# A change to a kernel

A Trainium2 kernel in raw Bass. Each change is traced through the code before it is run; then its result is given, and at the end why.

## The inputs

The reference program's inputs, by name, type and shape:

~~~text
x: float32 [16, 128, 1024]
ctx_4096: float32 [16, 128, 1024]
L0_xattn_Wq: float32 [1024, 1024]
L0_xattn_bq: float32 [1024]
L0_xattn_Wk: float32 [1024, 256]
L0_xattn_bk: float32 [256]
L0_xattn_Wv: float32 [1024, 256]
L0_xattn_bv: float32 [256]
L0_xattn_Wo: float32 [1024, 1024]
L0_xattn_bo: float32 [1024]
L0_ffn_kernel: bool [1024, 1024]
L0_ffn_scale: float32 []
~~~

## The kernel

This version passes the check below. Parts that the changes do not touch are left out, as marked.

~~~python
import concourse.bass as bass
from concourse import mybir
F32 = mybir.dt.float32
F32R = mybir.dt.float32r
F16 = mybir.dt.float16
U8 = mybir.dt.uint8
ALU = mybir.AluOpType
ACT = mybir.ActivationFunctionType
AX = mybir.AxisListType.X
P = 128
N_BATCH = 16
D = 1024
KC = D // P
BLK = 512
N_BLK = N_BATCH * P // BLK
TPB = BLK // P
HD = 32
NKV = 8
G = 4
KV = NKV * HD
HI, LO = 0, 1
EPS = 1e-5
SOFTMAX_SCALE = float(HD) ** -0.5
# ... lines 24 to 27 left out
WRING = 3
CRING = 4
XRING = 4
KB = 1024
def wait(engine, semaphore, count):
    if isinstance(count, int) and count <= 0:
        return
    engine.wait_ge(semaphore, count)
def attention_ffn(nc, x, ctx_t, wq, bq, wkv, bk, bv, wo, bo, ffn_w, ffn_scale, out):
    base = (nc.sbuf_base + 31) // 32 * 32
    R_KV = base
    R_Q = R_KV + 32 * KB
    R_A1 = R_Q + 64 * KB
    R_A0 = R_A1 + 32 * KB
    R_W = R_A0 + 32 * KB
    R_C = R_W + WRING * 4 * KB
    R_O = R_C + CRING * 2 * KB
    R_S = R_O + 8 * KB
    R_END = R_S + 9 * KB
    def at(name, shape, dtype, offset):
        return nc.alloc_sbuf_tensor_at(name, shape, dtype, offset=offset)
    cursor = [R_END]
    def const(name, shape, dtype):
        size = 4
        for s in shape[1:]:
            size *= s
        t = at(name, shape, dtype, cursor[0])
# ... lines 55 to 61 stand in the diff
    x_raw = [at(f"x_raw{i}", [P, D], F32, R_W + i * 4 * KB if i < WRING else R_S + 4 * KB)
             for i in range(XRING)]
    proj = [at(f"proj{i}", [P, TPB, 2, P], F32R, R_O + i * 4 * KB) for i in range(2)]
    v_out = at("v_out", [P, TPB, KV], F32, R_S)
    wo_lo4 = at("wo_lo4", [P, KC // 2, 2, D], F32R, R_KV)
    wo_hi4 = at("wo_hi4", [P, KC // 2, 2, D], F32R, R_Q)
# ... lines 68 to 81 stand in the diff
    ffn_sign = const("ffn_sign", [P, KC], F32)
    bq_s = const("bq_s", [P, KC], F32)
    bk_s = const("bk_s", [P, 2], F32)
# ... lines 85 to 87 left out
    scale_d = const("scale_d", [P, 1], F32)
    minus_half = const("minus_half", [P, 1], F32)
    eps_s = const("eps_s", [P, 1], F32)
    st = const("st", [P, 2, 6], F32)
# ... lines 92 to 95 left out
    nb = [const(f"nb{i}", [P, G], F32) for i in range(2)]
    sums = [const(f"sums{i}", [P, G], F32) for i in range(2)]
    rsum = [const(f"rsum{i}", [P, G], F32) for i in range(2)]
# ... lines 99 to 105 stand in the diff
    S = {n: nc.alloc_semaphore(n) for n in (
        "const_loaded", "const_made", "c_loaded0", "c_loaded1", "c_loaded2", "c_loaded3",
        "wkv_loaded0", "wkv_loaded1", "wkv_loaded2",
# ... lines 109 to 124 left out
     x2t_ready, ffn_done, out_ready) = (S[n] for n in (
         "const_loaded", "const_made", "wkv_hi", "wkv_ready", "c_hi", "c_ready", "c_used",
         "kv_done", "k_hi", "kv_evac", "k_stored", "v_stored", "wq_hi", "wq_ready", "ln_step",
         "ln_var", "ln_ve", "ln_rstd", "xn_ready", "xt_done", "xt_hi", "xt_ready", "q_done",
         "q_hi", "q_evac", "wo_hi", "wo_ready", "ffn_loaded", "ffn_ready", "kd_zeroed",
         "qk_done", "max_done", "neg_max_ready", "exp_done", "rsum_ready", "prob_ready",
# ... lines 131 to 136 left out
    wo_loaded = [S["wo_loaded0"], S["wo_loaded1"]]
    q_stored = [S["q_stored0"], S["q_stored1"]]
    kd_loaded = [S["kd_loaded0"], S["kd_loaded1"]]
    qv_loaded = [S["qv_loaded0"], S["qv_loaded1"]]
    x_in_loaded = [S["x_in_loaded0"], S["x_in_loaded1"]]
    out_stored = [S["out_stored0"], S["out_stored1"]]
    N_CONST_DMA = 5
    N_TILE = N_BATCH
    block = nc.Block()
    def wo_chunk(kk, part):
        half = wo_lo4 if kk < KC // 2 else wo_hi4
        return half[:, kk % (KC // 2), part, :]
    def act_of(n):
        return act[(n + 1) % 2]
    with block:
        @block.sync
        def _(sp):
            def load_c(n, k):
                wait(sp, c_ready, KC * n + k + 1 - CRING)
                sp.dma_start(c_raw[k % CRING][:, :],
                             ctx_t[k * P:(k + 1) * P, bass.ds(n * BLK, BLK)]).then_inc(c_loaded[k % CRING], 16)
            def store_kv(n):
# ... lines 159 to 168 left out
            for k in range(KC):
                load_c(0, k)
                wait(sp, wkv_ready, k + 1 - WRING)
                sp.dma_start(w_raw[k % WRING][:, 0:2 * KV],
                             wkv[k * P:(k + 1) * P, :]).then_inc(wkv_loaded[k % WRING], 16)
                if k == 1:
                    sp.dma_start(bq_s[:, :], bq).then_inc(const_loaded, 16)
                    sp.dma_start(bk_s[:, :], bk).then_inc(const_loaded, 16)
# ... lines 177 to 183 stand in the diff
            def load_x(i):
# ... lines 185 to 197 stand in the diff
                    q_d[n * TPB:(n + 1) * TPB, :, m, :, :].rearrange("b p h t -> p b (h t)"),
# ... lines 199 to 213 stand in the diff
                    store_q(n, m)
                    if m % 2 == 0 and n < N_BLK - 2:
                        load_x(4 * (n + 2) + m // 2)
                    if n == N_BLK - 1 and m == 1:
# ... lines 218 to 259 stand in the diff
        def _(pool):
            pool.memset(ident[:, :], 0.0).then_inc(const_made, 1)
            pool.memset(ffn_sign[:, :], 1.0).then_inc(const_made, 1)
            pool.memset(minus_half[:, :], -0.5).then_inc(const_made, 1)
            pool.memset(eps_s[:, :], EPS).then_inc(const_made, 1)
            pool.wait_ge(const_made, 4)
# ... lines 266 to 272 left out
            def load_wq(k):
                if k < WRING:
                    pool.wait_ge(wkv_ready, KC)
                else:
                    pool.wait_ge(wq_ready, k - WRING + 1)
                pool.dma_start(w_raw[k % WRING][:, :], wq[k * P:(k + 1) * P, :]).then_inc(wq_loaded[k % WRING], 16)
            for k in range(WRING - 1):
                load_wq(k)
            for k in range(KC):
# ... lines 282 to 313 stand in the diff
            load_wo(0)
            load_wo(1)
            for i in range(5, N_TILE):
# ... lines 317 to 319 left out
            pool.wait_ge(q_done, NKV * (N_BLK - 1))
            pool.memset(kd[:, :, :, :].rearrange("p a b c -> p (a b c)").bitcast(F32), 0.0).then_inc(kd_zeroed, 1)
# ... lines 322 to 339 stand in the diff
                inv_std(N_TILE + 2 * i, 0)
            inv_std(N_TILE + N_BATCH - 1, 1)
        @block.scalar
        def _(sc):
            def c_split(n, k):
                wait(sc, c_loaded[k % CRING], 16 * (2 * n + k // CRING + 1))
                if k < KC - 1:
                    wait(sc, c_used, (KC - 1) * (n - 1) + k + 1)
                else:
                    wait(sc, kv_done, 6 * n)
                sc.activation(act[0][:, k, HI, :], c_raw[k % CRING][:, :], ACT.Copy).then_inc(c_hi, 1)
            def k_evac(n):
                for j in range(2):
                    wait(sc, kv_done, 6 * n + j + 1)
                    wait(sc, k_stored, 8 * 16 * n)
                    sc.activation(proj[j][:, :, HI, :], bank[j][:, :].rearrange("p (b t) -> p b t", b=TPB),
                                  ACT.Identity, bias=bk_s[:, j:j + 1]).then_inc(k_hi, 1)
            for k in range(KC):
                c_split(0, k)
                sc.wait_ge(wkv_loaded[k % WRING], 16 * (k // WRING + 1))
                sc.activation(wkv_s[:, k, HI, :], w_raw[k % WRING][:, 0:2 * KV], ACT.Copy).then_inc(wkv_hi, 1)
            sc.wait_ge(const_loaded, 16 * N_CONST_DMA)
            def kv_block(n):
                for k in range(2):
                    c_split(n, k)
                k_evac(n - 1)
# ... lines 366 to 374 stand in the diff
                    wait(sc, xt_done, 2 * i + r + 1)
# ... lines 376 to 392 stand in the diff
                wait(sc, neg_max_ready, NKV * b + u + 1)
                wait(sc, tp_done, NKV * b + u - 1)
                for g in range(G):
                    last = sc.activation(pr[par][:, g, :], score[par][:, g * P:(g + 1) * P], ACT.Exp,
                                         bias=nb[par][:, g:g + 1], scale=SOFTMAX_SCALE,
                                         accum_out=sums[par][:, g:g + 1])
                last.then_inc(exp_done, 1)
            def pt_evac(b, u):
                wait(sc, tp_done, NKV * b + u + 1)
                wait(sc, pv_done, 2 * (b - 1) + u // 4 + 1)
                sc.activation(pt[:, u, :], prob_t[u % 2][:, :], ACT.Copy).then_inc(pt_ready, 1)
            def y_evac(b, half):
                wait(sc, pv_done, 2 * b + half + 1)
                wait(sc, o_done, 2 * b)
                sc.activation(yt[:, 4 * half:4 * half + 4, HI, :],
                              y_bank[:, :].rearrange("p (g q) -> p g q", g=G), ACT.Copy).then_inc(y_hi, 1)
            def x2t_evac(b, par, r):
                wait(sc, x2t_done, 2 * b + r + 1)
# ... lines 411 to 443 stand in the diff
                wait(dve, c_hi, KC * n + k + 1)
                dve.tensor_tensor(act[0][:, k, LO, :], c_raw[k % CRING][:, :], act[0][:, k, HI, :].bitcast(F32),
                                  ALU.subtract).then_inc(c_ready, 1)
            def kv_out(n):
# ... lines 448 to 464 left out
            def kv_block(n):
                for k in range(2):
                    c_split(n, k)
                kv_out(n - 1)
# ... lines 469 to 475 stand in the diff
                for h in range(2):
                    last = dve.bn_stats(st[:, h, :], src[:, h * 512:(h + 1) * 512])
                last.then_inc(ln_step, 1)
            def ln_settle(i):
                wait(dve, ln_step, i + 1)
# ... lines 481 to 486 left out
            def x_stats(i):
                wait(dve, x_loaded[i % XRING], 16 * (i // XRING + 1))
                ln_stats(i, x_raw[i % XRING])
                ln_settle(i)
                ln_aggregate(i % 2)
            def x_norm(i):
                ln_norm(i, i % 2, x_raw[i % XRING][:, :], x_raw[i % XRING][:, :], xn_ready)
            def xt_out(i):
                n, t = i // TPB, i % TPB
                for r in range(2):
                    wait(dve, xt_hi, 2 * i + r + 1)
                    dst = act_of(n)
                    dve.tensor_tensor(dst[:, 4 * r:4 * r + 4, LO, t * P:(t + 1) * P],
# ... lines 500 to 528 stand in the diff
                dve.tensor_reduce(mx[u % 2][:, :], score[u % 2][:, :].rearrange("p (g k) -> p g k", g=G),
                                  AX, ALU.max).then_inc(max_done, 1)
            def neg_max(b, u):
                wait(dve, max_done, NKV * b + u + 1)
                dve.tensor_scalar(nb[u % 2][:, :], mx[u % 2][:, :], -SOFTMAX_SCALE, None,
                                  ALU.mult).then_inc(neg_max_ready, 1)
            def recip(b, u):
                wait(dve, exp_done, NKV * b + u + 1)
                dve.reciprocal(rsum[u % 2][:, :], sums[u % 2][:, :]).then_inc(rsum_ready, 1)
            def normalise(b, u):
                wait(dve, rsum_ready, NKV * b + u + 1)
                for g in range(G):
                    last = dve.tensor_scalar(pr[u % 2][:, g, :], pr[u % 2][:, g, :],
                                             rsum[u % 2][:, g:g + 1], None, ALU.mult)
                last.then_inc(prob_ready, 1)
            def y_out(b, half):
                wait(dve, y_hi, 2 * b + half + 1)
                dst = yt[:, 4 * half:4 * half + 4, :, :]
                dve.tensor_tensor(dst[:, :, LO, :], y_bank[:, :].rearrange("p (g q) -> p g q", g=G),
                                  dst[:, :, HI, :].bitcast(F32), ALU.subtract).then_inc(y_ready, 1)
            def x2_out(b, i, par, h):
# ... lines 550 to 620 stand in the diff
                wait(pe, c_ready, KC * n + k + 1)
                if first_block:
                    wait(pe, wkv_ready, k + 1)
                a = act[0]
                for g in range(6):
                    if k == 0:
                        wait(pe, kv_evac, 6 * (n - 1) + g + 1)
                    for p, (w_part, a_part) in enumerate(((HI, HI), (HI, LO), (LO, HI))):
                        start, stop = k == 0 and p == 0, k == KC - 1 and p == 2
                        if g < 2:
                            last = pe.matmul(bank[g][:, :], wkv_s[:, k, w_part, g * P:(g + 1) * P],
                                             a[:, k, a_part, :], start=start, stop=stop)
                        else:
                            last = pe.matmul(bank[g][:, 0:KV], a[:, k, w_part, (g - 2) * P:(g - 1) * P],
                                             wkv_s[:, k, a_part, KV:2 * KV], start=start, stop=stop)
                    if k == KC - 1:
# ... lines 637 to 647 stand in the diff
                    wait(pe, xt_ready, 2 * (i - 1) + r + 1)
                    for k in range(4):
                        c = 4 * r + k
# ... lines 651 to 683 stand in the diff
                wait(pe, pt_ready, NKV * b + u - 1)
                for g in range(G):
                    last = pe.transpose(prob_t[u % 2][:, g * P:(g + 1) * P], pr[u % 2][:, g, :], ident[:, :])
                last.then_inc(tp_done, 1)
# ... lines 688 to 760 stand in the diff
            with pe.Fori(2, N_BATCH // 2) as i:
                step(2 * i, i, 0, True, True, True)
# ... lines 763 to 792 left out
~~~

## The check

Each version is built for the chip and then run in the instruction-level simulator with its race detector on. The run must end, and the outputs must be finite and agree with the reference within bounds. A version can fail by a data race, a semaphore race, a deadlock, NaN or inf, wrong values, a read of memory that it has not written, or a refusal by the build. The simulator fills memory that was never written with NaN and refuses most reads of bytes that still belong to an earlier tile. The race detector takes semaphore waits and drains, with what follows from them, as order. Queue order serves between TensorE's matmuls and transposes, except in the row-tile case below; on another engine it does not order a compute instruction's write after an earlier compute instruction's read, whatever the distance. It also counts as data races, when nothing orders them, two engines on one PSUM bank and 32-partition quadrant, reads included; two matmuls from different row tiles of one tiling mode into one bank and quadrant; and two Pool instructions in which different Q7 cores both read or both write the same 16 partitions, the cores being counted from each operand's start partition. A wait on an engine's compute instruction covers its earlier compute instructions. Most reads of SBUF or PSUM bytes last written under another tensor's name are refused, padding included.

## Change 1, to the kernel above

~~~diff
--- before.py
+++ after.py
@@ -55,7 +55,7 @@
         cursor[0] += (size + 31) // 32 * 32
         return t
     wkv_s = at("wkv_s", [P, KC, 2, 2 * KV], F32R, R_KV)
-    wq_s = at("wq_s", [P, KC, 2, D], F32R, R_Q)
+    wq_s = at("wq_s", [P, NKV, KC, 2, P], F32R, R_Q)
     act = [at(f"act{i}", [P, KC, 2, BLK], F32R, r) for i, r in ((0, R_A0), (1, R_A1))]
     w_raw = [at(f"w_raw{i}", [P, D], F32, R_W + i * 4 * KB) for i in range(WRING)]
     c_raw = [at(f"c_raw{i}", [P, BLK], F32, R_C + i * 2 * KB) for i in range(CRING)]
@@ -68,14 +68,15 @@
     ffn_s = at("ffn_s", [P, KC, D], F16, R_Q + 32 * KB)
     x_in = [at(f"x_in{i}", [P, D], F32, R_Q + (48 + 4 * i) * KB) for i in range(2)]
     x2 = [at(f"x2_{i}", [P, D], F32, R_Q + (56 + 4 * i) * KB) for i in range(2)]
-    kd = at("kd", [P, NKV, 2, G * P], F32R, R_A1)
-    pr = [at(f"pr{i}", [P, G, P], F32, R_A0 + i * 2 * KB) for i in range(2)]
-    pt = at("pt", [P, NKV, G * P], F32, R_A0 + 4 * KB)
-    yt = at("yt", [P, KC, 2, P], F32R, R_A0 + 20 * KB)
-    xn2 = at("xn2", [P, D], F32, R_A0 + 28 * KB)
-    xnt = [at(f"xnt{i}", [P, 2, KC, P], F16, R_W + i * 4 * KB) for i in range(2)]
-    wo_raw = [at(f"wo_raw{i}", [P, D], F32, R_C + i * 4 * KB) for i in range(2)]
-    ffn_raw = at("ffn_raw", [P, KC, D], U8, R_C)
+    kd = at("kd", [P, NKV, 2, 2 * P], F32R, R_A1)
+    ffn_raw = at("ffn_raw", [P, KC, D], U8, R_A1 + 24 * KB)
+    wo_raw = [at(f"wo_raw{i}", [P, D], F32, r) for i, r in enumerate(
+        (R_C, R_C + 4 * KB, R_A1 + 16 * KB, R_A1 + 20 * KB))]
+    yt = at("yt", [P, KC, 2, P], F32R, R_A0)
+    xn2 = at("xn2", [P, D], F32, R_A0 + 8 * KB)
+    xnt = [at(f"xnt{i}", [P, 2, KC, P], F16, R_A0 + (12 + 4 * i) * KB) for i in range(2)]
+    pr = [at(f"pr{i}", [P, G, P], F32, R_W + i * 2 * KB) for i in range(2)]
+    pt = at("pt", [P, NKV, G * P], F32, R_W + 4 * KB)
     q_s = [at("q_s0", [P, NKV, 2, P], F32R, R_S), at("q_s1", [P, NKV, 2, P], F32R, R_O)]
     v_s = [at("v_s0", [P, KV], F32, R_S + 8 * KB), const("v_s1", [P, KV], F32)]
     ident = const("ident", [P, P], F32)
@@ -99,7 +100,10 @@
     assert cursor[0] <= nc.sbuf_usable_end, (cursor[0], nc.sbuf_usable_end)
     bank = [nc.alloc_psum_tensor(f"bank{i}", [P, 512], F32) for i in range(8)]
     score, prob_t, x_t = bank[4:6], bank[6:8], bank[6:8]
-    y_bank, xt3 = bank[2], bank[3]
+    y_bank = bank[2]
+    o_bank = [bank[0], bank[1]]
+    x2t_bank = [bank[0], bank[2]]
+    ffn_bank = [bank[3], bank[1]]
     q_d = nc.dram_tensor("q_d", [N_BATCH, P, NKV, 2, P], F32)
     k_d = nc.dram_tensor("k_d", [N_BATCH, HD, NKV, 2, P], F32)
     v_d = nc.dram_tensor("v_d", [N_BATCH, P, KV], F32)
@@ -177,7 +181,7 @@
                     sp.dma_start(bv_s[:, :], bv.partition_broadcast(P)).then_inc(const_loaded, 16)
                     sp.dma_start(bo_s[:, :], bo.partition_broadcast(P)).then_inc(const_loaded, 16)
                     sp.dma_start(scale_s[:, :], ffn_scale.partition_broadcast(P)).then_inc(const_loaded, 16)
-            with sp.Fori(1, N_BLK) as n:
+            with sp.Fori(1, N_BLK - 1) as n:
                 for k in range(KC):
                     load_c(n, k)
                 store_kv(n - 1)
@@ -185,13 +189,16 @@
                 wait(sp, xt_done, 2 * (i - XRING + 1))
                 sp.dma_start(x_raw[i % XRING][:, :],
                              x[i * P:(i + 1) * P, :]).then_inc(x_loaded[i % XRING], 16)
+            for k in range(4):
+                load_c(N_BLK - 1, k)
+            store_kv(N_BLK - 2)
             wait(sp, wq_ready, KC)
-            for i in range(3):
+            for i in range(XRING):
+                load_x(i)
+                load_c(N_BLK - 1, 4 + i)
+            for i in range(XRING, 2 * XRING):
                 load_x(i)
             store_kv(N_BLK - 1)
-            wait(sp, v_stored, 16 * N_BLK)
-            for i in range(3, 2 * XRING):
-                load_x(i)
             def store_q(n, m):
                 wait(sp, q_evac, NKV * n + m + 1)
                 sp.dma_start(
@@ -199,15 +206,22 @@
                     proj[m % 2][:, :, :, :].rearrange("p b h t -> p b (h t)").bitcast(F32),
                 ).then_inc(q_stored[m % 2], 16)
             def load_kd(b, half):
-                for g in range(G):
-                    sp.dma_start(
-                        kd[g * HD:(g + 1) * HD, 4 * half:4 * half + 4, :, g * P:(g + 1) * P]
-                        .rearrange("p c h t -> p (c h) t").bitcast(F32),
-                        k_d[b, :, 4 * half:4 * half + 4, :, :].rearrange("d c h t -> d (c h) t"),
-                    ).then_inc(kd_loaded[half], 16)
+                for e in range(2):
+                    for part in range(2):
+                        row = (2 * e + part) * HD
+                        sp.dma_start(
+                            kd[row:row + HD, 4 * half:4 * half + 4, :, e * P:(e + 1) * P]
+                            .rearrange("p c h t -> p (c h) t").bitcast(F32),
+                            k_d[b, :, 4 * half:4 * half + 4, :, :].rearrange("d c h t -> d (c h) t"),
+                        ).then_inc(kd_loaded[half], 16)
             def load_qv(b, par):
-                sp.dma_start(q_s[par][:, :, :, :].rearrange("p c h t -> p (c h t)").bitcast(F32),
-                             q_d[b].rearrange("p c h t -> p (c h t)")).then_inc(qv_loaded[par], 16)
+                for e in range(2):
+                    for part in range(2):
+                        row = (2 * e + part) * HD
+                        for pair in range(2):
+                            g = 2 * pair + e
+                            sp.dma_start(q_s[par][row:row + HD, :, pair, :].bitcast(F32),
+                                         q_d[b, g * HD:(g + 1) * HD, :, part, :]).then_inc(qv_loaded[par], 16)
                 sp.dma_start(v_s[par][:, :], v_d[b]).then_inc(qv_loaded[par], 16)
             for n in range(N_BLK):
                 for m in range(NKV):
@@ -218,42 +232,42 @@
                         wait(sp, k_stored, 8 * 16 * N_BLK)
                         wait(sp, q_stored[0], 16 * 4)
                         wait(sp, q_stored[1], 16 * 4)
+                        wait(sp, v_stored, 16 * N_BLK)
+                        wait(sp, xt_done, 2 * N_TILE)
                         wait(sp, kd_zeroed, 1)
-                        wait(sp, xt_done, 2 * N_TILE)
                         load_kd(0, 0)
+                        load_qv(0, 0)
                         load_kd(0, 1)
-                        load_qv(0, 0)
             wait(sp, q_stored[0], 16 * 4 * N_BLK)
             wait(sp, q_stored[1], 16 * 4 * N_BLK)
             wait(sp, q_done, NKV * N_BLK)
-            def step(b, i, par, attn, tail2):
+            def step(b, i, par, attn, more, t3):
                 if attn:
                     wait(sp, x2_ready, 2 * (b - 2) + 2)
                     sp.dma_start(x_in[par][:, :], x[bass.ds(b * P, P), :]).then_inc(x_in_loaded[par], 16)
-                if attn != "last":
-                    if attn:
-                        wait(sp, pv_done, 2 * b)
-                        load_qv(b + 1, 1 - par)
-                        wait(sp, qk_done, NKV * b + 4)
-                        load_kd(b + 1, 0)
-                if tail2:
-                    wait(sp, out_ready, 2 * (b - 2) + 2)
-                    sp.dma_start(out[bass.ds((b - 2) * P, P), :], x2[par][:, :]).then_inc(out_stored[par], 16)
-                if attn and attn != "last":
+                if t3:
+                    wait(sp, out_ready, 2 * (b - 3) + 2)
+                    sp.dma_start(out[bass.ds((b - 3) * P, P), :], x2[1 - par][:, :]).then_inc(out_stored[1 - par], 16)
+                if more:
+                    wait(sp, pv_done, 2 * b)
+                    load_qv(b + 1, 1 - par)
+                    wait(sp, qk_done, NKV * b + 4)
+                    load_kd(b + 1, 0)
                     wait(sp, qk_done, NKV * b + 8)
                     load_kd(b + 1, 1)
-            step(0, 0, 0, True, False)
-            step(1, 0, 1, True, False)
-            step(2, 1, 0, True, True)
-            step(3, 1, 1, True, True)
-            with sp.Fori(2, N_BATCH // 2 - 1) as i:
-                step(2 * i, i, 0, True, True)
-                step(2 * i + 1, i, 1, True, True)
+            step(0, 0, 0, True, True, False)
+            step(1, 0, 1, True, True, False)
+            step(2, 1, 0, True, True, False)
+            step(3, 1, 1, True, True, True)
             last = N_BATCH // 2 - 1
-            step(2 * last, last, 0, True, True)
-            step(2 * last + 1, last, 1, "last", True)
-            step(N_BATCH, last + 1, 0, False, True)
-            step(N_BATCH + 1, last + 1, 1, False, True)
+            with sp.Fori(2, last) as i:
+                step(2 * i, i, 0, True, True, True)
+                step(2 * i + 1, i, 1, True, True, True)
+            step(2 * last, last, 0, True, True, True)
+            step(2 * last + 1, last, 1, True, False, True)
+            step(N_BATCH, last + 1, 0, False, False, True)
+            step(N_BATCH + 1, last + 1, 1, False, False, True)
+            step(N_BATCH + 2, last + 2, 0, False, False, True)
             wait(sp, out_stored[0], 16 * N_BATCH // 2)
             wait(sp, out_stored[1], 16 * N_BATCH // 2)
         @block.gpsimd
@@ -282,32 +296,37 @@
                 if k + WRING - 1 < KC:
                     load_wq(k + WRING - 1)
                 pool.wait_ge(wq_loaded[k % WRING], 16 * (k // WRING + 1))
-                pool.tensor_copy(wq_s[:, k, HI, :], w_raw[k % WRING][:, :]).then_inc(wq_hi, 1)
+                raw = w_raw[k % WRING][:, :].rearrange("p (m c) -> p m c", m=NKV)
+                pool.tensor_copy(wq_s[:, :, k, HI, :], raw).then_inc(wq_hi, 1)
                 pool.wait_ge(wq_hi, k + 1)
-                pool.tensor_tensor(wq_s[:, k, LO, :], w_raw[k % WRING][:, :], wq_s[:, k, HI, :].bitcast(F32),
+                pool.tensor_tensor(wq_s[:, :, k, LO, :], raw, wq_s[:, :, k, HI, :].bitcast(F32),
                                    ALU.subtract).then_inc(wq_ready, 1)
             def inv_std(i, par):
                 wait(pool, ln_var, i + 1)
                 pool.tensor_tensor(ve[:, :], mv[par][:, 1:2], eps_s[:, :], ALU.add).then_inc(ln_ve, 1)
                 wait(pool, ln_ve, i + 1)
                 pool.tensor_tensor(rstd[par][:, :], ve[:, :], minus_half[:, :], ALU.pow).then_inc(ln_rstd, 1)
+            def wo_slot(k):
+                return wo_raw[k % 2 + 2 * (k // 4)]
             def load_wo(k):
-                if k < 2:
+                if k == 0:
                     pool.wait_ge(c_ready, KC * N_BLK)
-                else:
+                if k == 4:
+                    pool.wait_ge(q_done, NKV * (N_BLK - 1))
+                if k % 4 >= 2:
                     pool.wait_ge(wo_ready, k - 1)
-                pool.dma_start(wo_raw[k % 2][:, :], wo[k * P:(k + 1) * P, :]).then_inc(wo_loaded[k % 2], 16)
+                pool.dma_start(wo_slot(k)[:, :], wo[k * P:(k + 1) * P, :]).then_inc(wo_loaded[k % 2], 16)
             def split_wo(k):
                 pool.wait_ge(wo_loaded[k % 2], 16 * (k // 2 + 1))
                 if k == 0:
                     pool.wait_ge(kv_done, 6 * N_BLK)
-                if k == KC // 2:
-                    pool.wait_ge(q_done, NKV * N_BLK)
-                pool.tensor_copy(wo_chunk(k, HI), wo_raw[k % 2][:, :]).then_inc(wo_hi, 1)
+                if k >= KC // 2:
+                    pool.wait_ge(q_done, NKV * (N_BLK - 1) + k - 3)
+                pool.tensor_copy(wo_chunk(k, HI), wo_slot(k)[:, :]).then_inc(wo_hi, 1)
                 pool.wait_ge(wo_hi, k + 1)
-                pool.tensor_tensor(wo_chunk(k, LO), wo_raw[k % 2][:, :], wo_chunk(k, HI).bitcast(F32),
+                pool.tensor_tensor(wo_chunk(k, LO), wo_slot(k)[:, :], wo_chunk(k, HI).bitcast(F32),
                                    ALU.subtract).then_inc(wo_ready, 1)
-                if k + 2 < KC:
+                if k % 4 < 2:
                     load_wo(k + 2)
             for i in range(5):
                 inv_std(i, i % 2)
@@ -322,18 +341,19 @@
             def add_bo(b, i, par):
                 wait(pool, x_in_loaded[par], 16 * (i + 1))
                 pool.tensor_tensor(x_in[par][:, :], x_in[par][:, :], bo_s[:, :], ALU.add).then_inc(xbo_ready, 1)
+            load_wo(4)
+            load_wo(5)
+            pool.dma_start(ffn_raw[:, :, :], ffn_w.rearrange("(k p) n -> p k n", p=P)).then_inc(ffn_loaded, 16)
             for k in range(KC // 2, KC):
                 split_wo(k)
             add_bo(0, 0, 0)
             add_bo(1, 0, 1)
-            pool.wait_ge(wo_ready, KC)
-            pool.dma_start(ffn_raw[:, :, :], ffn_w.rearrange("(k p) n -> p k n", p=P)).then_inc(ffn_loaded, 16)
-            pool.wait_ge(ffn_loaded, 16)
-            for k in range(KC):
-                pool.tensor_scalar(ffn_s[:, k, :], ffn_raw[:, k, :], ffn_sign[:, k:k + 1], None,
-                                   ALU.mult).then_inc(ffn_ready, 1)
             inv_std(N_TILE, 0)
-            with pool.Fori(1, N_BATCH // 2) as i:
+            add_bo(2, 1, 0)
+            inv_std(N_TILE + 1, 1)
+            add_bo(3, 1, 1)
+            inv_std(N_TILE + 2, 0)
+            with pool.Fori(2, N_BATCH // 2) as i:
                 add_bo(2 * i, i, 0)
                 inv_std(N_TILE + 2 * i - 1, 1)
                 add_bo(2 * i + 1, i, 1)
@@ -366,9 +386,8 @@
                 for k in range(2, KC):
                     c_split(n, k)
             kv_block(1)
-            with sc.Fori(2, N_BLK) as n:
+            with sc.Fori(2, N_BLK - 1) as n:
                 kv_block(n)
-            k_evac(N_BLK - 1)
             def xt_evac(i):
                 n, t = i // TPB, i % TPB
                 for r in range(2):
@@ -376,17 +395,25 @@
                     wait(sc, q_done, NKV * (n - 1))
                     sc.activation(act_of(n)[:, 4 * r:4 * r + 4, HI, t * P:(t + 1) * P],
                                   x_t[r][:, :].rearrange("p (k t) -> p k t", k=4), ACT.Copy).then_inc(xt_hi, 1)
-            for i in range(TPB):
-                xt_evac(i)
-            for n in range(N_BLK):
+            for k in range(KC):
+                c_split(N_BLK - 1, k)
+                if k == 1:
+                    k_evac(N_BLK - 2)
+                if k in (3, 5, 7):
+                    xt_evac((k - 3) // 2)
+            xt_evac(3)
+            k_evac(N_BLK - 1)
+            def q_out(n, m):
+                wait(sc, q_done, NKV * n + m + 1)
+                if n == 0:
+                    wait(sc, k_stored, 8 * 16 * N_BLK)
+                wait(sc, q_stored[m % 2], 16 * (4 * n + m // 2))
+                sc.activation(proj[m % 2][:, :, HI, :], bank[m % 4][:, :].rearrange("p (b t) -> p b t", b=TPB),
+                              ACT.Identity, bias=bq_s[:, m:m + 1]).then_inc(q_hi, 1)
+            for n in range(N_BLK - 1):
                 for m in range(NKV):
-                    wait(sc, q_done, NKV * n + m + 1)
-                    if n == 0:
-                        wait(sc, k_stored, 8 * 16 * N_BLK)
-                    wait(sc, q_stored[m % 2], 16 * (4 * n + m // 2))
-                    sc.activation(proj[m % 2][:, :, HI, :], bank[m % 4][:, :].rearrange("p (b t) -> p b t", b=TPB),
-                                  ACT.Identity, bias=bq_s[:, m:m + 1]).then_inc(q_hi, 1)
-                    if m % 2 == 0 and n < N_BLK - 1:
+                    q_out(n, m)
+                    if m % 2 == 0:
                         xt_evac(TPB * (n + 1) + m // 2)
             def exps(b, u):
                 par = u % 2
@@ -411,33 +438,50 @@
                 if r == 0:
                     wait(sc, ffn_done, 2 * (b - 2) + 2)
                 sc.activation(xnt[par][:, HI, 4 * r:4 * r + 4, :],
-                              xt3[:, :].rearrange("p (k t) -> p k t", k=4), ACT.Copy,
+                              x2t_bank[r][:, :].rearrange("p (k t) -> p k t", k=4), ACT.Copy,
                               scale=FFN_UP).then_inc(x2t_hi, 1)
-            def step(b, par, attn, tail1, tail2):
+            def ffn_weights(k):
+                sc.activation(ffn_s[:, k, :], ffn_raw[:, k, :], ACT.Copy,
+                              scale=ffn_sign[:, k:k + 1]).then_inc(ffn_ready, 1)
+            for m in range(NKV // 2):
+                q_out(N_BLK - 1, m)
+            sc.wait_ge(wo_ready, KC // 2)
+            for u in range(NKV):
+                exps(0, u)
+                if u:
+                    pt_evac(0, u - 1)
+                if u % 2:
+                    q_out(N_BLK - 1, NKV // 2 + u // 2)
+                if u == 4:
+                    sc.wait_ge(const_made, 7)
+                    sc.wait_ge(ffn_loaded, 16)
+                if u >= 4:
+                    ffn_weights(u - 4)
+            def step(b, par, attn, t1, t2, first=False):
                 for u in range(NKV):
+                    if u == 6 and attn:
+                        y_evac(b, 0)
                     if attn:
                         exps(b, u)
-                    if u == 0:
-                        if tail2:
-                            x2t_evac(b - 2, par, 1)
-                        if tail1:
-                            pt_evac(b - 1, 7)
-                            y_evac(b - 1, 1)
-                    elif attn:
+                    if u == 0 and t1:
+                        pt_evac(b - 1, 7)
+                        if first:
+                            y_evac(b - 1, 0)
+                        y_evac(b - 1, 1)
+                    if u == 7 and t1:
+                        x2t_evac(b - 1, 1 - par, 0)
+                        x2t_evac(b - 1, 1 - par, 1)
+                    if u and attn:
                         pt_evac(b, u - 1)
-                    if u == 5 and attn:
-                        y_evac(b, 0)
-                    if u == 7 and tail1:
-                        x2t_evac(b - 1, 1 - par, 0)
-            step(0, 0, True, False, False)
-            step(1, 1, True, True, False)
+                    if first and u < 4:
+                        ffn_weights(4 + u)
+            step(1, 1, True, True, False, first=True)
             step(2, 0, True, True, True)
             step(3, 1, True, True, True)
             with sc.Fori(2, N_BATCH // 2) as i:
                 step(2 * i, 0, True, True, True)
                 step(2 * i + 1, 1, True, True, True)
             step(N_BATCH, 0, False, True, True)
-            step(N_BATCH + 1, 1, False, False, True)
         @block.vector
         def _(dve):
             def c_split(n, k):
@@ -469,7 +513,7 @@
                 for k in range(2, KC):
                     c_split(n, k)
             kv_block(1)
-            with dve.Fori(2, N_BLK) as n:
+            with dve.Fori(2, N_BLK - 1) as n:
                 kv_block(n)
             def ln_stats(i, src):
                 wait(dve, ln_rstd, i - 1)
@@ -500,29 +544,33 @@
                                       x_t[r][:, :].rearrange("p (k t) -> p k t", k=4),
                                       dst[:, 4 * r:4 * r + 4, HI, t * P:(t + 1) * P].bitcast(F32),
                                       ALU.subtract).then_inc(xt_ready, 1)
-            for i in range(3):
-                x_stats(i)
-                x_norm(i)
+            for k in range(KC):
+                c_split(N_BLK - 1, k)
+                if k == 1:
+                    kv_out(N_BLK - 2)
+                if k % 2:
+                    x_stats(k // 2)
+                    if k > 1:
+                        xt_out(k // 2 - 1)
+                    x_norm(k // 2)
+            xt_out(3)
             kv_out(N_BLK - 1)
-            xt_out(0)
-            x_stats(3)
-            x_norm(3)
-            for i in range(1, TPB):
-                xt_out(i)
             x_stats(TPB)
-            for n in range(N_BLK):
+            def q_out(n, m):
+                wait(dve, q_hi, NKV * n + m + 1)
+                dve.scalar_tensor_tensor(
+                    out=proj[m % 2][:, :, LO, :], in0=bank[m % 4][:, :].rearrange("p (b t) -> p b t", b=TPB),
+                    scalar=bq_s[:, m:m + 1], in1=proj[m % 2][:, :, HI, :].bitcast(F32),
+                    op0=ALU.add, op1=ALU.subtract).then_inc(q_evac, 1)
+            for n in range(N_BLK - 1):
                 for m in range(NKV):
                     i = TPB * (n + 1) + m // 2
-                    if m % 2 == 0 and i < N_TILE:
+                    if m % 2 == 0:
                         x_norm(i)
-                    if m % 2 == 1 and i + 1 < N_TILE:
+                    elif i + 1 < N_TILE:
                         x_stats(i + 1)
-                    wait(dve, q_hi, NKV * n + m + 1)
-                    dve.scalar_tensor_tensor(
-                        out=proj[m % 2][:, :, LO, :], in0=bank[m % 4][:, :].rearrange("p (b t) -> p b t", b=TPB),
-                        scalar=bq_s[:, m:m + 1], in1=proj[m % 2][:, :, HI, :].bitcast(F32),
-                        op0=ALU.add, op1=ALU.subtract).then_inc(q_evac, 1)
-                    if m % 2 == 0 and i < N_TILE:
+                    q_out(n, m)
+                    if m % 2 == 0:
                         xt_out(i)
             def row_max(b, u):
                 wait(dve, qk_done, NKV * b + u + 1)
@@ -550,71 +598,83 @@
                 wait(dve, o_done, 2 * b + h + 1)
                 wait(dve, xbo_ready, b + 1)
                 wait(dve, out_stored[par], 16 * i)
-                dve.tensor_tensor(x2[par][:, h * 512:(h + 1) * 512], bank[h][:, :],
+                dve.tensor_tensor(x2[par][:, h * 512:(h + 1) * 512], o_bank[h][:, :],
                                   x_in[par][:, h * 512:(h + 1) * 512], ALU.add).then_inc(x2_ready, 1)
-            def x2_stats(b, par):
-                wait(dve, x2_ready, 2 * b + 2)
-                ln_stats(N_TILE + b, x2[par])
-                ln_settle(N_TILE + b)
+            def x2_stats(b, par, h):
+                wait(dve, x2_ready, 2 * b + h + 1)
+                if h == 0:
+                    wait(dve, ln_rstd, N_TILE + b - 1)
+                last = dve.bn_stats(st[:, h, :], x2[par][:, h * 512:(h + 1) * 512])
+                if h == 1:
+                    last.then_inc(ln_step, 1)
+                    ln_settle(N_TILE + b)
             def x2_norm(b, par):
                 wait(dve, x2t_done, 2 * b)
                 ln_norm(N_TILE + b, par, x2[par][:, :], xn2[:, :], xn2_ready)
             def x2t_out(b, par, r):
                 wait(dve, x2t_hi, 2 * b + r + 1)
                 dve.scalar_tensor_tensor(
-                    out=xnt[par][:, LO, 4 * r:4 * r + 4, :], in0=xt3[:, :].rearrange("p (k t) -> p k t", k=4),
+                    out=xnt[par][:, LO, 4 * r:4 * r + 4, :],
+                    in0=x2t_bank[r][:, :].rearrange("p (k t) -> p k t", k=4),
                     scalar=FFN_UP, in1=xnt[par][:, HI, 4 * r:4 * r + 4, :],
                     op0=ALU.mult, op1=ALU.subtract).then_inc(x2t_ready, 1)
             def ffn_out(b, par, h):
                 wait(dve, ffn_done, 2 * b + h + 1)
                 cols = slice(h * 512, (h + 1) * 512)
-                dve.scalar_tensor_tensor(out=x2[par][:, cols], in0=bank[0][:, :], scalar=scale_d[:, 0:1],
+                dve.scalar_tensor_tensor(out=x2[par][:, cols], in0=ffn_bank[h][:, :], scalar=scale_d[:, 0:1],
                                          in1=x2[par][:, cols], op0=ALU.mult, op1=ALU.add).then_inc(out_ready, 1)
             def unit(b, u, attn, prev):
                 pb, pu = (b, u - 1) if u else (b - 1, NKV - 1)
+                if prev:
+                    recip(pb, pu)
+                    normalise(pb, pu)
                 if attn:
                     row_max(b, u)
                     neg_max(b, u)
-                if prev:
-                    recip(pb, pu)
-                    normalise(pb, pu)
-            def step(b, i, par, attn, tail1, tail2):
+            def step(b, i, par, attn, t1, t2, t3, first=False):
                 for u in range(NKV):
-                    unit(b, u, attn, tail1 if u == 0 else attn)
-                    if u == 0:
-                        if tail2:
-                            x2t_out(b - 2, par, 1)
-                        if tail1:
-                            y_out(b - 1, 1)
-                        if tail2:
-                            ffn_out(b - 2, par, 0)
-                    if u == 3 and tail1:
+                    if u == 4 and t1:
                         x2_out(b - 1, i - 1 + par, 1 - par, 0)
-                    if u == 5:
-                        if tail1:
+                        x2_stats(b - 1, 1 - par, 0)
+                    if u == 7 and t1:
+                        x2_norm(b - 1, 1 - par)
+                    unit(b, u, attn, t1 if u == 0 else attn)
+                    if u == 0 and t3:
+                        ffn_out(b - 3, 1 - par, 1)
+                    if u == 1 and t1:
+                        if first:
+                            y_out(b - 1, 0)
+                        y_out(b - 1, 1)
+                    if u == 6:
+                        if t1:
                             x2_out(b - 1, i - 1 + par, 1 - par, 1)
-                            x2_stats(b - 1, 1 - par)
+                            x2_stats(b - 1, 1 - par, 1)
                         if attn:
                             y_out(b, 0)
-                        if tail1:
+                        if t1:
                             ln_aggregate(1 - par)
-                    if u == 6 and tail1:
-                        x2_norm(b - 1, 1 - par)
                     if u == 7:
-                        if tail1:
+                        if t2:
+                            ffn_out(b - 2, par, 0)
+                        if t1:
                             x2t_out(b - 1, 1 - par, 0)
-                        if tail2:
-                            ffn_out(b - 2, par, 1)
+                            x2t_out(b - 1, 1 - par, 1)
+            for m in range(NKV // 2):
+                q_out(N_BLK - 1, m)
             dve.wait_ge(const_made, 7)
-            step(0, 0, 0, True, False, False)
-            step(1, 0, 1, True, True, False)
-            step(2, 1, 0, True, True, True)
-            step(3, 1, 1, True, True, True)
+            for u in range(NKV):
+                unit(0, u, True, u > 0)
+                if u % 2:
+                    q_out(N_BLK - 1, NKV // 2 + u // 2)
+            step(1, 0, 1, True, True, False, False, first=True)
+            step(2, 1, 0, True, True, True, False)
+            step(3, 1, 1, True, True, True, True)
             with dve.Fori(2, N_BATCH // 2) as i:
-                step(2 * i, i, 0, True, True, True)
-                step(2 * i + 1, i, 1, True, True, True)
-            step(N_BATCH, N_BATCH // 2, 0, False, True, True)
-            step(N_BATCH + 1, N_BATCH // 2, 1, False, False, True)
+                step(2 * i, i, 0, True, True, True, True)
+                step(2 * i + 1, i, 1, True, True, True, True)
+            step(N_BATCH, N_BATCH // 2, 0, False, True, True, True)
+            step(N_BATCH + 1, N_BATCH // 2, 1, False, False, True, True)
+            step(N_BATCH + 2, N_BATCH // 2 + 1, 0, False, False, False, True)
         @block.tensor
         def _(pe):
             def kv_chunk(n, k, first_block):
@@ -637,11 +697,6 @@
                         last.then_inc(kv_done, 1)
                 if k < KC - 1:
                     last.then_inc(c_used, 1)
-            for k in range(KC):
-                kv_chunk(0, k, True)
-            with pe.Fori(1, N_BLK) as n:
-                for k in range(KC):
-                    kv_chunk(n, k, False)
             def transpose_x(i):
                 wait(pe, xn_ready, i + 1)
                 for r in range(2):
@@ -651,33 +706,46 @@
                         last = pe.transpose(x_t[r][:, k * P:(k + 1) * P],
                                             x_raw[i % XRING][:, c * P:(c + 1) * P], ident[:, :])
                     last.then_inc(xt_done, 1)
+            def q_chunks(n, m, k0, k1):
+                if k0 == 0:
+                    wait(pe, q_evac, NKV * n + m - 3)
+                for k in range(k0, k1):
+                    for p, (w_part, a_part) in enumerate(((HI, HI), (HI, LO), (LO, HI))):
+                        last = pe.matmul(bank[m % 4][:, :], wq_s[:, m, k, w_part, :],
+                                         act_of(n)[:, k, a_part, :], start=k == 0 and p == 0,
+                                         stop=k == KC - 1 and p == 2)
+                if k1 == KC:
+                    last.then_inc(q_done, 1)
+            for k in range(KC):
+                kv_chunk(0, k, True)
+            with pe.Fori(1, N_BLK - 1) as n:
+                for k in range(KC):
+                    kv_chunk(n, k, False)
             pe.wait_ge(const_made, 6)
-            for i in range(TPB):
-                transpose_x(i)
+            for k in range(KC):
+                kv_chunk(N_BLK - 1, k, False)
+                if k in (3, 5, 7):
+                    transpose_x((k - 3) // 2)
+            transpose_x(3)
             pe.wait_ge(wq_ready, KC)
             pe.wait_ge(kv_evac, 6 * N_BLK)
-            for n in range(N_BLK):
+            for n in range(N_BLK - 1):
                 wait(pe, xt_ready, 2 * TPB * (n + 1))
-                a = act_of(n)
                 for m in range(NKV):
-                    wait(pe, q_evac, NKV * n + m - 3)
-                    for k in range(KC):
-                        for p, (w_part, a_part) in enumerate(((HI, HI), (HI, LO), (LO, HI))):
-                            last = pe.matmul(bank[m % 4][:, :], wq_s[:, k, w_part, m * P:(m + 1) * P],
-                                             a[:, k, a_part, :], start=k == 0 and p == 0,
-                                             stop=k == KC - 1 and p == 2)
-                    last.then_inc(q_done, 1)
-                    if m % 2 == 0 and n < N_BLK - 1:
+                    q_chunks(n, m, 0, KC)
+                    if m % 2 == 0:
                         transpose_x(TPB * (n + 1) + m // 2)
             def scores(b, i, par, u):
                 if u == 0:
-                    wait(pe, qv_loaded[par], 32 * (i + 1))
+                    wait(pe, qv_loaded[par], 9 * 16 * (i + 1))
                 if u % 4 == 0:
                     wait(pe, kd_loaded[u // 4], 4 * 16 * (b + 1))
                 wait(pe, exp_done, NKV * b + u - 1)
-                for p, (q_part, k_part) in enumerate(((HI, HI), (HI, LO), (LO, HI))):
-                    last = pe.matmul(score[u % 2][:, :], q_s[par][:, u, q_part, :], kd[:, u, k_part, :],
-                                     start=p == 0, stop=p == 2)
+                for pair in range(2):
+                    for k_part in (HI, LO):
+                        last = pe.matmul(score[u % 2][:, pair * 2 * P:(pair + 1) * 2 * P],
+                                         q_s[par][:, u, pair, :], kd[:, u, k_part, :],
+                                         start=k_part == HI, stop=k_part == LO)
                 last.then_inc(qk_done, 1)
             def transpose_p(b, u):
                 wait(pe, prob_ready, NKV * b + u + 1)
@@ -688,73 +756,95 @@
             def attend(b, par, half):
                 wait(pe, pt_ready, NKV * b + 4 * half + 4)
                 wait(pe, y_ready, 2 * b + half)
+                if half == 1:
+                    wait(pe, x2t_ready, 2 * b)
                 for c in range(4):
                     u = 4 * half + c
                     last = pe.matmul(y_bank[c * HD:(c + 1) * HD, :], v_s[par][:, u * HD:(u + 1) * HD],
                                      pt[:, u, :], start=True, stop=True)
                 last.then_inc(pv_done, 1)
-            def project(b, quarter):
-                h, k0 = quarter // 2, 4 * (quarter % 2)
-                if quarter == 0:
-                    wait(pe, y_ready, 2 * b + 2)
-                    wait(pe, out_ready, 2 * (b - 1) + 1)
-                if quarter == 2:
-                    wait(pe, x2_ready, 2 * b)
-                for k in range(k0, k0 + 4):
+            def project(b, s0, s1):
+                for s in range(s0, s1):
+                    h, k = s // KC, s % KC
+                    if s == 0:
+                        wait(pe, y_ready, 2 * b + 1)
+                        wait(pe, x2t_ready, 2 * b - 1)
+                    if s == 4:
+                        wait(pe, y_ready, 2 * b + 2)
+                    if s == KC:
+                        wait(pe, out_ready, 2 * (b - 2) + 2)
                     for p, (y_part, w_part) in enumerate(((HI, HI), (HI, LO), (LO, HI))):
-                        last = pe.matmul(bank[h][:, :], yt[:, k, y_part, :],
+                        last = pe.matmul(o_bank[h][:, :], yt[:, k, y_part, :],
                                          wo_chunk(k, w_part)[:, h * 512:(h + 1) * 512],
                                          start=k == 0 and p == 0, stop=k == KC - 1 and p == 2)
-                if quarter % 2:
-                    last.then_inc(o_done, 1)
-            def transpose_x2(b, r):
+                    if k == KC - 1:
+                        last.then_inc(o_done, 1)
+            def transpose_x2(b, attn):
                 wait(pe, xn2_ready, b + 1)
-                wait(pe, x2t_ready, 2 * b + r)
-                for k in range(4):
-                    c = 4 * r + k
-                    last = pe.transpose(xt3[:, k * P:(k + 1) * P], xn2[:, c * P:(c + 1) * P], ident[:, :])
-                last.then_inc(x2t_done, 1)
-            def ffn(b, par, h, k0, k1):
-                if k0 == 0:
-                    wait(pe, x2t_ready, 2 * b + 2)
-                    if h == 0:
-                        wait(pe, out_ready, 2 * b)
-                    else:
-                        wait(pe, out_ready, 2 * b + 1)
-                for k in range(k0, k1):
+                wait(pe, y_ready, 2 * b + (3 if attn else 2))
+                for r in range(2):
+                    for k in range(4):
+                        c = 4 * r + k
+                        last = pe.transpose(x2t_bank[r][:, k * P:(k + 1) * P],
+                                            xn2[:, c * P:(c + 1) * P], ident[:, :])
+                    last.then_inc(x2t_done, 1)
+            def ffn(b, par, s0, s1, projecting):
+                for s in range(s0, s1):
+                    h, k = s // KC, s % KC
+                    if s == 0:
+                        wait(pe, x2t_ready, 2 * b + 2)
+                        wait(pe, out_ready, 2 * (b - 1) + 1)
+                    if s == KC and projecting:
+                        wait(pe, x2_ready, 2 * (b + 1) + 2)
                     for part in (HI, LO):
-                        last = pe.matmul(bank[0][:, :], xnt[par][:, part, k, :],
+                        last = pe.matmul(ffn_bank[h][:, :], xnt[par][:, part, k, :],
                                          ffn_s[:, k, h * 512:(h + 1) * 512],
                                          start=k == 0 and part == HI, stop=k == KC - 1 and part == LO)
-                if k1 == KC:
-                    last.then_inc(ffn_done, 1)
-            def step(b, i, par, attn, tail1, tail2):
+                    if k == KC - 1:
+                        last.then_inc(ffn_done, 1)
+            O_AT = {1: (0, 3), 2: (3, 6), 3: (6, 9), 4: (9, 12), 5: (12, 16)}
+            def step(b, i, par, attn, t1, t2, first=False):
                 for u in range(NKV):
                     if attn:
                         scores(b, i, par, u)
                     if u == 0:
-                        if tail2:
-                            transpose_x2(b - 2, 1)
-                        if tail1:
+                        if t2:
+                            ffn(b - 2, par, 0, 3, t1)
+                        if t1:
                             transpose_p(b - 1, 7)
+                        if t2:
+                            ffn(b - 2, par, 3, 6, t1)
+                        if first:
+                            attend(b - 1, 1 - par, 0)
+                        if t1:
                             attend(b - 1, 1 - par, 1)
-                        if tail2:
-                            ffn(b - 2, par, 0, 0, KC)
-                    if 1 <= u <= 4 and tail1:
-                        project(b - 1, u - 1)
-                    if u in (5, 6) and tail2:
-                        if u == 5 and tail1:
-                            wait(pe, x2_ready, 2 * b - 1)
-                        ffn(b - 2, par, 1, 4 * (u - 5), 4 * (u - 4))
+                    if u in O_AT and t1:
+                        project(b - 1, *O_AT[u])
+                    if u == 6 and t2:
+                        ffn(b - 2, par, 6, 11, t1)
+                    if u == 7:
+                        if t2:
+                            ffn(b - 2, par, 11, 13, t1)
+                        if t1:
+                            transpose_x2(b - 1, attn)
+                        if t2:
+                            ffn(b - 2, par, 13, 16, t1)
                     if u and attn:
                         transpose_p(b, u - 1)
                     if u == 5 and attn:
                         attend(b, par, 0)
-                    if u == 7 and tail1:
-                        transpose_x2(b - 1, 0)
-            step(0, 0, 0, True, False, False)
+            wait(pe, xt_ready, 2 * N_TILE)
+            for m in range(NKV // 2):
+                q_chunks(N_BLK - 1, m, 0, KC)
+            for u in range(NKV):
+                scores(0, 0, 0, u)
+                h = KC // 2 * (u % 2)
+                q_chunks(N_BLK - 1, NKV // 2 + u // 2, h, h + KC // 2)
+                if u:
+                    transpose_p(0, u - 1)
             pe.wait_ge(wo_ready, KC)
-            step(1, 0, 1, True, True, False)
+            pe.wait_ge(q_evac, NKV * N_BLK)
+            step(1, 0, 1, True, True, False, first=True)
             pe.wait_ge(ffn_ready, KC)
             step(2, 1, 0, True, True, True)
             step(3, 1, 1, True, True, True)
~~~

### Trace

**Step 1. Hunks in order.**
- Layout: `wq_s` becomes [P,NKV,KC,2,P]. `kd` halves to 16 KB. `ffn_raw` and `wo_raw[2:4]` move to R_A1, `yt`, `xn2`, `xnt` sit in R_A0, and `pr`, `pt` go over R_W and R_C.
- PSUM: `o_bank` 0,1; `x2t_bank` 0,2; `ffn_bank` 3,1; `y_bank` 2.
- Sync: last kv block unrolled, `load_kd`/`load_qv` repacked, output stores lag three steps.
- Pool: `wq_s` view, four `wo` slots, FFN weight conversion removed, `add_bo` order.
- Scalar: kv/x interleave, `q_out`, `ffn_weights`, new `step` with `first`.
- Vector: the same interleave, `unit` reordered, `y_out` moved to u=1 (half 1) and u=6, new `step`.
- Tensor: `q_chunks`, paired scores, `project` and `ffn` by slot, new `step`.

**Step 2. R_A1 and R_W.** `kd` covers bytes 0..16K of R_A1, `wo_raw[2]` 16..20K, `wo_raw[3]` 20..24K, `ffn_raw` 24..32K. `act[1]` serves q blocks 0 and 2, and both the memset and `load_wo(4)` stand behind `q_done` 24. `pt` spans R_W+4K..R_W+20K, over `wo_raw[0:2]`; `sc.wait_ge(wo_ready, KC // 2)` precedes the first `exps`, and chunks 4..7 use slots 2 and 3. Both regions are closed.

**Step 3. R_Q.** Each m of `wq_s` is 8 KB. Chunk k=4 overwrites m=0 after `q_done` 24+4-3=25, and k=7 overwrites m=3 after 28. `ffn_weights(0..3)` writes R_Q+32..40K, which is m=4. Scalar has by then passed `q_out(3,5)`, hence `q_done` 30. `ffn_weights(4..7)` lies over m=5, also done. `x_in` waits `q_done` 32. No overlap is live.

**Step 4. Repacked scores.** Rows (2e+part)*32 hold q part `part` of head 2*pair+e, and `kd` puts the same k in columns e*128 for both parts. HI plus LO gives (qh+ql)(kh+kl) at score column pair*256+e*128 = g*128. Does pair 1's `start` harm pair 0? The Trainium skill's PSUM page says the flag clears bits, not data, and pair 0 is already complete. `load_qv` issues 8+1 DMAs, matching `9 * 16 * (i + 1)`; `kd_loaded` gets 4 DMAs per half, matching 64*(b+1).

**Step 5. Startup, batch 0.** PE runs `scores(0,..,u)`, half a `q_chunks`, then `transpose_p(0,u-1)`. It makes no `attend` here. Vector runs only `unit(0,u)` and `q_out`, so no `y_out` occurs and `y_ready` is 0. Scalar runs `exps`, `pt_evac(0,0..6)`, `q_out`. At u=7 scalar waits `q_done` 32, which the second half of m=7 gives; DVE's `q_out(3,7)` then gives `q_evac` 32. PE passes `wo_ready` 8 and `q_evac` 32 and enters step(1, first=True).

**Step 6. PE in step 1, u=0.** `scores(1,0)` raises `qk_done` to 9. `transpose_p(0,7)` needs `prob_ready` 8, given by DVE's u=0 unit. `attend(0,0)` waits `pt_ready` 4 and `y_ready` 0, and raises `pv_done` to 1. Next comes `attend(0,1)`: `pt_ready` 8 arrives from scalar's `pt_evac(0,7)`, then `wait(pe, y_ready, 2 * b + half)` asks for 1. Only `y_out` increments `y_ready`.

**Step 7. Who supplies y_ready 1?** Scalar's `y_evac(0,0)` at u=0 waits `pv_done` 1, so `y_hi` reaches 1. On DVE, u=0 of step 1 runs `unit(1,0)`: `recip(0,7)`, `normalise(0,7)`, `row_max(1,0)` with `qk_done` 9, then `neg_max`. There is no `y_out` at u=0. At u=1 `unit(1,1)` comes first. Its `recip(1,0)` waits `exp_done` 9, which scalar's `exps(1,0)` gives before its u=0 tail. Then `row_max(1,1)` waits `qk_done` 8+1+1=10. Only after `unit` does the code reach `if u == 1 and t1: if first: y_out(b - 1, 0)`.

**Step 8. Is qk_done 10 reachable?** It comes from `scores(1,1)`, at the top of PE's u=1 iteration, after `attend(0,1)` in the same instruction stream. The semaphore wait holds the PE sequencer; the skill's TensorE page allows only LDWEIGHTS to be pulled ahead of in-flight MATMULs, while MATMULs stay in program order. Thus:
- PE waits `y_ready` 1, from DVE's `y_out(0,0)`.
- DVE waits `qk_done` 10, from PE's `scores(1,1)`.
Scalar also stops, in `y_evac(0,1)` on `pv_done` 2. No other engine increments these counts. The cycle is closed.

**Step 9. Does the steady state share it?** In step 2, `attend(1,1)` waits `y_ready` 3. The third increment is `y_out(1,0)`, made by DVE at u=6 of step 1, before `row_max(2,1)`. The cycle belongs only to the `first` path, where half 0 was deferred into step 1.

**Step 10. Bank 1 in the drain.** `ffn(15)` has no projecting wait at s=8, since t1 is false by DVE's matching step (PE's tail lines are left out). Its s=0 waits are `x2t_ready` 32 and `out_ready` 29. DVE reads bank 1 in `ffn_out(14,1)` at u=0 of step 17, after both increments. Nothing printed orders that read with the PE write, so a bank race is suspected at the very end. In earlier steps `x2_ready` 2(b+1)+2 implies `project`'s own `out_ready` wait, which covers bank 1.

**Step 11. Pool and sync.** `add_bo(2)` needs sync step 2, which needs `x2_ready` 2 from step 1. `x2_out(0)` and `x2_out(1)` need only `xbo_ready` 1 and 2, supplied earlier. The x2 buffers' `out_stored` counts equal the per-parity index. These introduce no second cycle.

**Step 12. Ranking.** The PE/DVE cycle in step 1 is independent of timing and lies long before the possible bank 1 race of step 17, which execution cannot reach. The forecast is a deadlock during batch 1, with PE in `attend(0,1)` and DVE in `row_max(1,1)`.

Verdict before the run: it deadlocks (chance of passing: 3 in 100).

### Result

The version deadlocked.

~~~text
DeadlockException: Deadlock detected!
simulate(): machine quiescent with 62 timeline(s) still parked — deadlock:
  core 0 I-1399: parked on SemWait { wait: SyncWait { sync_type: semaphore, id: 162, ant_name: Some("pv_done"), wait_mode: sem_ge_imm, wait_value: Some(2), wait_reg: None }, receive_overhead_ns: 8 }
  core 0 I-2406: parked on SemWait { wait: SyncWait { sync_type: semaphore, id: 154, ant_name: Some("qk_done"), wait_mode: sem_ge_imm, wait_value: Some(10), wait_reg: None }, receive_overhead_ns: 7 }
[cut]
~~~

## Trying a fix

Steps 6 to 8 found this. `pv_done` 2 fits scalar's `y_evac(0, 1)`, `qk_done` 10 DVE's `row_max(1, 1)`; PE's `y_ready` line is likely among the cut ones. `y_out(0, 0)` must precede `unit(1, 1)`. Step 10's bank 1 race needs `out_ready` 30 before `ffn(15)` reaches slot 8.

~~~diff
--- before.py
+++ after.py
@@ -642,7 +642,7 @@
                     if u == 0 and t3:
                         ffn_out(b - 3, 1 - par, 1)
+                    if u == 0 and first:
+                        y_out(b - 1, 0)
                     if u == 1 and t1:
-                        if first:
-                            y_out(b - 1, 0)
                         y_out(b - 1, 1)
                     if u == 6:
@@ -795,4 +795,6 @@
                         wait(pe, x2t_ready, 2 * b + 2)
                         wait(pe, out_ready, 2 * (b - 1) + 1)
+                    if s == KC and not projecting:
+                        wait(pe, out_ready, 2 * b)
                     if s == KC and projecting:
                         wait(pe, x2_ready, 2 * (b + 1) + 2)
~~~

After `unit(1, 0)`, `y_out(0, 0)` needs only `y_hi` 1, which follows `attend(0, 0)`; `y_ready` 1 then frees `attend(0, 1)` and `scores(1, 1)`. In the drain, `out_ready` 30 comes from `ffn_out(14, 1)`, whose `ffn_done` 30 PE gave in step 16, so no new cycle appears. The remaining risk is a hidden fault in later steps or left-out lines; the counts traced for batches 1 to 3 and the drain agree. Chance of passing: 83 in 100.

The patched version passed the check.

The run bears the cause out: the added wait can only hold PE back, so it is the moved `y_out(0, 0)` that ended the deadlock. No chip ran the patched version. The patch cures the cycle and keeps the change: DVE still does the same work, with `y_out(0, 0)` before `unit(1, 1)`. The "must precede `unit(1, 1)`" above is stricter than needed: a place before `row_max(1, 1)`, inside that unit, would also break the cycle, since `recip(1, 0)` and `normalise(1, 0)` do not wait on the blocked PE. The bank 1 wait was not tested alone, and its need rests on a step 17 call in left-out PE lines. `pv_done` 2 also fits sync's `wait(sp, pv_done, 2 * b)` in step 1.

## Why change 1 failed

By the code, an engine's wait holds back its later instructions, so the supplier of a count must not stand behind its waiter. Before the change, `attend(0, 0)` and `y_out(0, 0)` both ran in step 0. The cycle would hang a chip too. For bank 1, which no printed message reports, PE may write only after DVE's read; before the change, both `ffn` halves shared bank 0, each behind its own `out_ready` wait.

The trace in hindsight. The forecast was right, by the real cause; steps 6 to 8 decided it, and their counts hold.

Step 11 is false in "need only `xbo_ready` 1 and 2": `x2_out` also waits `o_done` 2b+h+1 (1, 2 for batch 0; 3, 4 for batch 1). Its `out_stored` count is 0 for these two batches, so that wait is skipped.

Step 10's numbers hold (`x2t_ready` 32, `out_ready` 29). It leaned on the left-out PE tail, and the deadlock came before it could be tested. The patched version adds the `out_ready` 30 wait, so its pass does not show whether the race would have been reported without it. Step 9's claim that only the `first` path has the cycle is supported by the pass.

To carry over. When work moves to another place in an engine's stream, as into a special first step here, follow each engine's stream and check that no increment stands behind a wait whose own supplier stands, directly or through other engines, behind the wait that this increment must release.
